# A change to a kernel

A Trainium2 kernel in raw Bass. Each change is traced through the code before it is run; then its result is given, and at the end why.

## The inputs

From the reference program:

~~~python
kernel_name = 'mk_xattn_ffn_d2_seqx_r4_4503e3'
~~~

The reference program's inputs, by name, type and shape:

~~~text
x: float32 [2, 512, 512]
ctx_2048: float32 [2, 1024, 512]
L0_ffn_gate_w: float32 [8, 512]
L0_ffn_w1: float32 [8, 512, 1024]
L0_ffn_w2: float32 [8, 1024, 512]
L0_ffn_w3: float32 [8, 512, 1024]
L1_xattn_Wq: float32 [512, 512]
L1_xattn_bq: float32 [512]
L1_xattn_Wkv: float32 [512, 1024]
L1_xattn_bkv: float32 [1024]
L1_xattn_Wp: float32 [512, 512]
L1_xattn_bp: float32 [512]
L1_ffn_w_gate: float32 [2048, 512]
L1_ffn_w_up: float32 [2048, 512]
L1_ffn_w_down: float32 [512, 2048]
L1_ffn_ln_weight: float32 [2048]
~~~

## The kernel

This version passes the check below. Parts that the changes do not touch are left out, as marked.

~~~python
from contextlib import ExitStack
import concourse.bass as bass
from concourse import mybir
F32 = mybir.dt.float32
BF16 = mybir.dt.bfloat16
F16 = mybir.dt.float16
I16 = mybir.dt.int16
I32 = mybir.dt.int32
U8 = mybir.dt.uint8
ALU = mybir.AluOpType
ACT = mybir.ActivationFunctionType
X = mybir.AxisListType.X
BYTES = {F32: 4, I32: 4, BF16: 2, F16: 2, I16: 2, U8: 1}
P = 128
B, SQ, SK, D = 2, 512, 1024, 512
H, HD = 16, 32
T = B * SQ
NT = T // P
NC = B * SK // P
KC = D // P
E, EH = 8, 1024
EC = EH // P
SLOTS = 2 * T // P + E - 1
FI = 2048
FC = FI // P
UNITS = B * H
QT, KT = SQ // P, SK // P
HALF = KT - QT
WID = [SQ if k < HALF else SQ - P * (k - HALF) for k in range(KT)]
OFF = [sum(WID[:k]) for k in range(KT)]
NP = sum(WID)
KBLK, QBLK = 4, 4
KROW = KBLK * HD
VROW = KROW + 2
QROW = QBLK * HD
K3 = 3 * HD
K2 = 2 * HD
MAGIC = 12582912.0
LN255 = 5.541263545158426
MASKED = -1.0e30
F16_UNIT = 2.0 ** -24
PBUFS, TBUFS = 6, 4
SCALE = float(HD) ** -0.5
LN_EPS, RMS_EPS = 1e-5, 1e-6
SBUFS = 3
CONSTS = 14
LN_STEPS = 3 * NT + 6
R_ASSIGNED, R_SLOTS, R_STEPS = 17, 28, 35
R_FIRST, R_GATHER, R_LAST = R_STEPS + 2 * NT, R_STEPS + 2 * NT + 8, R_STEPS + 4 * NT + 9
LAST_AT = float((SLOTS - 1) * P)
GT = NT // 2
LN_APPLIED = (LN_STEPS + 2 * GT + 6, LN_STEPS + 4 * GT + 12)
LN_BASE = (0, LN_STEPS, 2 * LN_STEPS + 6, 2 * LN_STEPS + 6 + 2 * NT)
X4_TURNS = (13, 15, 17, 19)
HIDDEN_TURNS = (24, 26)
LN_AT, RMS_AT = 8, 20
def at(u):
    return u + 1
def past(u, n):
    return not isinstance(u, int) or u >= n
def within(u, n):
    return not isinstance(u, int) or u < n
def sweep(eng, n, body, tail=1):
    for u in range(2):
        body(u, u, 0, u == 0, u == n - 1)
    pairs = max((n - 2 - tail) // 2, 0)
    if pairs:
        with eng.Fori(1, pairs + 1) as i:
            body(2 * i, 0, i, False, False)
            body(2 * i + 1, 1, i, False, False)
    for u in range(2 + 2 * pairs, n):
        body(u, u % 2, u // 2, False, u == n - 1)
def sweep4(eng, n, body):
    for u in range(4):
        body(u, u, 0, u == 0, u == n - 1)
    with eng.Fori(1, n // 4 - 1) as i:
        for a in range(4):
            body(4 * i + a, a, i, False, False)
    for u in range(n - 4, n):
        body(u, u % 4, u // 4, False, u == n - 1)
def turn_rows(pe, rows, ready, base, turned, copied, banks, ident):
    for t in range(NT):
        pe.wait_ge(ready, base + t + 1)
        if t >= 2:
            pe.wait_ge(copied, t - 1)
        for c in range(KC):
            ins = pe.transpose(banks[t % 2][:, c * P:(c + 1) * P], rows[:, t, c * P:(c + 1) * P], ident)
        ins.then_inc(turned, 1)
def program(nc, x, ctx_in, gate_w, w1, w2, w3, Wq, bq, Wkv, bkv, Wp, bp, w_gate, w_up, w_down, ln_w, out):
    with ExitStack() as stack:
        def sem(name):
            return stack.enter_context(nc.semaphore(name))
        ARENA = 207 * 1024
        arena = stack.enter_context(nc.sbuf_tensor("arena", [P, ARENA], U8))
        scores = stack.enter_context(nc.psum_tensor("scores", [P, 6 * 512], F32))
        bank4, bank5 = scores[:, 2048:2560], scores[:, 2560:3072]
        bank6 = stack.enter_context(nc.psum_tensor("bank6", [P, 512], F32))
        bank7 = stack.enter_context(nc.psum_tensor("bank7", [P, 512], F32))
        class Region:
            def __init__(self, start, end=ARENA):
                self.start, self.at, self.end = start, start, end
            def take(self, dtype, *shape):
                n = BYTES[dtype]
                for s in shape:
                    n *= s
                view = arena[:, self.at:self.at + n].bitcast(dtype)
                self.at += (n + 31) // 32 * 32
                assert self.at <= self.end, "the region is full"
                names = "abcdef"[:len(shape)]
                if len(shape) > 1:
                    sizes = {names[i]: shape[i] for i in range(len(shape))}
                    view = view.rearrange(f"p ({' '.join(names)}) -> p {' '.join(names)}", **sizes)
                return view
        kst_d = nc.dram_tensor("kst_d", (H, K3, B * SK), BF16, kind="Internal").ap()
        qst_d = nc.dram_tensor("qst_d", (H, K3, T), BF16, kind="Internal").ap()
        xs_d = nc.dram_tensor("xs_d", (SLOTS * P, D), F32, kind="Internal").ap()
        tern_d = nc.dram_tensor("tern_d", (3, P, FI * D // P), BF16, kind="Internal").ap()
        v_d = nc.dram_tensor("v_d", (NC, P, D), F32, kind="Internal").ap()
        ys_d = nc.dram_tensor("ys_d", ((SLOTS - 1) * P, D), F32, kind="Internal").ap()
# ... lines 120 to 123 left out
        svrow = keep.take(F32, D)
        idf = keep.take(F32, P)
        idb = keep.take(BF16, P)
        mask_q = keep.take(BF16, P)
# ... lines 128 to 142 left out
        X_IN = 16 * NT // 2
# ... lines 144 to 220 left out
        XT = rm.take(F32, KC, T)
# ... lines 222 to 229 left out
        WCOLS = 4 * D
# ... lines 231 to 236 left out
        WT_AT = ARENA - 2 * 2 * FI * KC
        wT = [Region(WT_AT + w * 2 * FI * KC).take(BF16, FC, KC, P) for w in range(2)]
        rq = Region(base, WT_AT)
        XT3 = rq.take(F32, KC, T)
        wp_sb = rq.take(F32, KC, D)
        bp_row = rq.take(F32, D)
        oh = rq.take(F32, NT, D)
# ... lines 244 to 275 left out
        def last_bank(t):
            return scores[:, t * 512:(t + 1) * 512] if t < 4 else (bank4, bank5, bank6, bank7)[t - 4][:, :]
# ... lines 278 to 294 left out
        def context_parts(u):
            rows = kvrow.rearrange("p b h t c -> p b h (t c)")
            view = rows[:, bass.ds(u // KT, 1), :, bass.ds((u % KT) * KROW, KBLK * HD)]
            return view.rearrange("p b h (c d) -> p (b h) c d", d=HD)
        def by_pe(n):
            return n % TBUFS == TBUFS - 1
        def p16_tile(n):
            i = n % PBUFS
            return p16[i // 2][:, i % 2]
        def pT_tile(n):
            i = n % TBUFS
            return pT[i // 2][:, i % 2]
        def pT_words(n):
            return pT_tile(n).rearrange("p c n -> p (c n)").bitcast(I32)
        def o_bank(t):
            if t in (GT, GT + 1):
                return scores[:, 1024 + (t % 2) * 512:1536 + (t % 2) * 512]
            return (bank6, bank7)[t % 2][:, :]
        def x4_bank(t):
            return ((bank4, bank5), (bank6, bank7))[t // GT][t % 2]
        w_rows = [w_gate, w_up, w_down.rearrange("o (c n) -> (o c) n", n=D)]
        def by_head(row):
            return row.rearrange("p (h d) -> p h d", h=H)
        def each(col, shape):
            return col.rearrange("p (n o) -> p n o", o=1).broadcast_to([P] + shape)
# ... lines 320 to 345 left out
        moe_added = sem("moe_added")
# ... lines 347 to 356 left out
        p_turned, pT_made = sem("p_turned"), sem("pT_made")
        av_done, a_post = sem("av_done"), sem("a_post")
        o_turned, oT_ready, o_proj, o_added = (sem(n) for n in ("o_turned", "oT_ready", "o_proj", "o_added"))
# ... lines 360 to 374 left out
        def _(sp):
            k_rows = kst_d.rearrange("h r n -> (h r) n").rearrange("(m p) n -> p m n", p=P)
            def load_ctx(u):
                if u >= 4:
                    sp.wait_ge(ctx_turned, u - 3)
                    sp.wait_ge(c1_done, u - 3)
                    sp.wait_ge(cr_done, u - 3)
                sp.dma_start(cin[u % 4], ctx_t[u]).then_inc(ctx_loaded[u % 4], 16)
            def load_pieces(u):
                if u >= 2:
                    sp.wait_ge(wpiece_done, u - 1)
                for w in range(3):
                    sp.dma_start(wpiece[u % 2][:, w], w_rows[w][u * P:(u + 1) * P, :]).then_inc(wpiece_loaded[u % 2], 16)
            def load_x(t):
                if t >= 2:
                    sp.wait_ge(ln_step, 2 * (t - 1))
                sp.dma_start(xres[:, t], x_t[:, t]).then_inc(x_loaded[t % 2], 16)
            def store_v(u):
                sp.wait_ge(vf_done, u + 1)
                sp.dma_start(v_d[u], vf[:, u % 2]).then_inc(v_stored[u % 2], 16)
            def turn_k(u):
                sp.wait_ge(krow_ready, u + 1)
                if u >= 2:
                    sp.wait_ge(kst_stored[u % 2], 16 * (u // 2))
                sp.dma_start_transpose(kTbuf[u % 2], krow[u % 2].rearrange("p h c d -> p (h c d)")).then_inc(kT_in[u % 2], 16)
# ... lines 400 to 415 left out
            def stage_turned(u):
                a, k = u % 4, u // 4
                b, h = divmod(u, H)
                if b == 0:
                    sp.wait_ge(qs_step, 4 + 2 * (h // (H // 2)))
                else:
                    sp.wait_ge(ones_set, 11)
                if u >= 4:
                    sp.wait_ge(st_done, KT * (u - 3))
                sp.dma_start_transpose(kA[a], kvrow[:, b, h].rearrange("p t c -> p (t c)")).then_inc(kq_in[a], 16)
                sp.dma_start_transpose(qA[a], qrow[:, b, h].rearrange("p t c -> p (t c)")).then_inc(kq_in[a], 16)
            def stage_copies(u):
                a, k = u % 4, u // 4
                b, h = divmod(u, H)
                sp.wait_ge(kq_in[a], 32 * (k + 1))
                sp.dma_start(kC[a][0:K2], kA[a][0:K2]).then_inc(kq_copied[a], 16)
                sp.dma_start(qC[a][0:K2], qA[a][HD:HD + K2]).then_inc(kq_copied[a], 16)
                if u >= 2:
                    sp.wait_ge(pv_done, 4 * (u - 1))
                sp.dma_start(vst[u % 2][:, :, 0:KROW], kvrow[:, b, h]).then_inc(v_in[u % 2], 16)
# ... lines 436 to 476 left out
            def load_keys(h):
                sp.dma_start(khead[h % 2][0:K3, :], kst_d[h]).then_inc(k_loaded[h % 2], 16)
            def load_queries(h):
                sp.dma_start(qhead[h % 2][0:K3, :], qst_d[h]).then_inc(k_loaded[h % 2], 16)
            sp.wait_ge(moe_added, 3 * NT)
            load_keys(0)
            load_keys(1)
            q_rows = qst_d.rearrange("h r n -> (h r) n").rearrange("(m p) n -> p m n", p=P)
            def stage_q(u):
                sp.wait_ge(kT_in[u % 2], 16 * (NC // 2 + u // 2 + 1))
                if u >= 2:
                    sp.wait_ge(q0_in[u % 2], X_IN + 16 * (u // 2))
                    sp.wait_ge(qst_stored[u % 2], 16 * (u // 2))
                sp.dma_start(qhead[0][0:K3, u * P:(u + 1) * P], qTbuf[u % 4][0:K3, 0]).then_inc(q0_in[u % 2], 16)
                sp.dma_start(q_rows[:, :, u * P:(u + 1) * P], qTbuf[u % 4]).then_inc(qst_stored[u % 2], 16)
# ... lines 492 to 505 left out
            for n in range(H * NT):
                h, t = divmod(n, NT)
                if not by_pe(n):
                    if n >= TBUFS:
                        sp.wait_ge(av_done, n - TBUFS + 1)
                    sp.wait_ge(p_ready, n + 1)
                    sp.dma_start_transpose(pT_tile(n), p16_tile(n).bitcast(F16)).then_inc(pT_in[n % TBUFS], 16)
                if t == NT - 1 and h + 2 < H:
                    sp.wait_ge(s_done, 2 * NT * (h + 1))
                    load_keys(h + 2)
                    load_queries(h + 2)
            sp.wait_ge(a_post, 3 * H)
            sp.dma_start_transpose(wdT.rearrange("p c m n -> p (c m) n"), tern_d[2]).then_inc(wT_in, 16)
            sp.dma_start(lnw, ln_w.partition_broadcast(P)).then_inc(lnw_loaded, 16)
# ... lines 520 to 524 left out
        def _(pool):
            n = 0
            def made(ins):
                nonlocal n
                ins.then_inc(consts_made, 1)
                n += 1
                pool.wait_ge(consts_made, n)
# ... lines 532 to 600 left out
            def load_chunk(g):
                w, c, a = g // 4, g % 4, g % 2
                if w < 2:
                    src = w_rows[w].rearrange("(o p) n -> p o n", p=P)[:, 4 * c:4 * c + 4]
                    pool.dma_start(wchunk[a].rearrange("p (o n) -> p o n", n=D), src).then_inc(w_in[a], 16)
                else:
                    pool.dma_start(wchunk[a], w_down[c * P:(c + 1) * P, :]).then_inc(w_in[a], 16)
            def f(ins):
                ins.then_inc(w_step, 1)
# ... lines 610 to 635 left out
            def stage_v(u, a):
                pool.tensor_copy(vhead[a], vint[:, :, bass.ds(u * HD, HD)]).then_inc(v_staged, 1)
            def make_bias(h, t):
                n = NT * h + t
                i = n % SBUFS
                pool.wait_ge(s_read, 2 * n + 2)
                pool.tensor_scalar(ebias[i], nmx[i][:, 0:1], nmx[i][:, 1:2], LN255, ALU.min, ALU.add).then_inc(bias_ready, 1)
            def bias_head(h):
                for t in range(NT):
                    make_bias(h, t)
                    if t == NT - 2 and 0 < h < H - 1:
                        pool.wait_ge(av_done, 8 * h)
                        stage_v(h + 1, (h + 1) % 2)
            pool.wait_ge(moe_added, 3 * NT)
            pool.wait_ge(v_made, 3 * NC // 4)
            stage_v(0, 0)
# ... lines 652 to 664 left out
        def _(pe):
            pe.wait_ge(consts_made, CONSTS)
            def turn_ctx(u, a, k):
                pe.wait_ge(ctx_loaded[a], 16 * (k + 1))
                if past(u, 2):
                    pe.wait_ge(ctxT_ready, at(u - 2))
                for c in range(KC):
                    ins = pe.transpose((bank6, bank4)[a % 2][:, c * P:(c + 1) * P], cin[a][:, c * P:(c + 1) * P], idf)
                ins.then_inc(ctx_turned, 1)
# ... lines 674 to 693 left out
            def smax(u, b, t, k):
                s = 1024 * (t % 2)
                if t == 0:
                    pe.wait_ge(kq_in[b], 32 * (k + 1))
                if past(u, 1) or t >= 2:
                    pe.wait_ge(max_done, QT * u + t - 1)
                q = qA[b][:, t]
                keys = kA[b].rearrange("p t n -> p (t n)")
                pe.matmul(scores[:, s:s + 512], q, keys[:, 0:512], start=True, stop=True)
                n = (t + 1) * P
                pe.matmul(scores[:, s + 512:s + 512 + n], q, keys[:, 512:512 + n], start=True, stop=False)
                pe.matmul(scores[:, s + 512 + n - P:s + 512 + n], idb, mask_q, start=False, stop=True).then_inc(smax_done, 1)
            def turn_m(u, b):
                pe.wait_ge(m_step, 2 * u + 2)
                view = bank6[:].bitcast(BF16)
                for t in range(QT):
                    ins = pe.transpose(view[K2:K2 + 2, t * P:(t + 1) * P], mparts[:, t, 0:2], idb)
                ins.then_inc(m_turned, 1)
# ... lines 712 to 784 left out
            def turn_xn(t):
                pe.wait_ge(ln_step, LN_APPLIED[t // GT] + t + 1)
                if t >= 2:
                    pe.wait_ge(xT_ready, t if t <= GT + 1 else t + 1)
                bank = (bank4, bank5)[t % 2]
                for c in range(KC):
                    ins = pe.transpose(bank[:, c * P:(c + 1) * P], xn[:, t, c * P:(c + 1) * P], idf)
                ins.then_inc(xn_turned, 1)
            def group_logits(g):
                pe.wait_ge(xT_ready, GT + 1 if g == 0 else NT + 2)
                for c in range(KC):
                    ins = pe.matmul(scores[0:E, g * 512:(g + 1) * 512], gwT[:, c], XT[:, c, g * 512:(g + 1) * 512], start=c == 0, stop=c == KC - 1)
                ins.then_inc(logits_done, 1)
            def turn_logits(g):
                pe.wait_ge(xT_ready, GT + 2 if g == 0 else NT + 3)
                for t in range(g * GT, (g + 1) * GT):
                    ins = pe.transpose(bank7[:, t * E:(t + 1) * E], lgT[0:E, t * P:(t + 1) * P], idf[0:E, 0:E])
                ins.then_inc(logits_done, 1)
            for t in range(GT):
# ... lines 804 to 818 left out
            def turn_slot(u, a, k):
                pe.wait_ge(xs_loaded[a], 16 * (k + a))
                for c in range(KC):
                    ins = pe.transpose(bank6[:, c * P:(c + 1) * P], xsin[a][:, c * P:(c + 1) * P], idf)
                ins.then_inc(xs_turned, 1)
            for t in range(NT):
# ... lines 825 to 829 left out
            pe.wait_ge(r_step, R_LAST)
            for g, bank in enumerate((bank4, bank5)):
                for t in range(4):
                    ins = pe.transpose(bank[:, t * P:(t + 1) * P], ohl[:, 4 * g + t], idf)
                ins.then_inc(oh_turned, 1)
            def slot(u, a, k, first, last):
# ... lines 836 to 846 left out
                if not last:
                    turn_slot(u + 1, 1 - a, k + a)
                for half, bank in enumerate((bank4, bank5)):
                    pe.wait_ge(h_done, 2 * u + half + 1)
                    if first:
                        pe.wait_ge(ohT_ready, half + 1)
                    for c in range(4):
                        ins = pe.transpose(bank[:, c * P:(c + 1) * P], hb[:, (4 * half + c) * P:(4 * half + c + 1) * P], idf)
                    ins.then_inc(h_turned, 1)
                pe.wait_ge(w2_loaded[a], 16 * (k + 1))
                for half, ready in enumerate((hT0_ready, hT1_ready)):
                    pe.wait_ge(ready, at(u))
                    if half == 0 and not first:
# ... lines 860 to 871 left out
            def turn_x(t):
                pe.wait_ge(x3_ready, t + 1)
                if t >= 2:
                    pe.wait_ge(x3T_ready, t - 1)
                for c in range(KC):
                    ins = pe.transpose(scores[:, (t % 2) * 512 + c * P:(t % 2) * 512 + (c + 1) * P], xn3[:, t, c * P:(c + 1) * P], idf)
                ins.then_inc(x3_turned, 1)
            def project_q(u):
                pe.wait_ge(x3T_ready, u + 1)
                if u >= 2:
                    pe.wait_ge(qf_done, u - 1)
                s = 1024 + (u % 2) * 512
                for c in range(KC):
                    ins = pe.matmul(scores[:, s:s + 512], XT3[:, c, u * P:(u + 1) * P], wq_sb[:, c, :], start=c == 0, stop=c == KC - 1)
                ins.then_inc(q_proj, 1)
            for t in range(QT):
                turn_x(t)
            pe.wait_ge(wq_loaded, 32)
            project_q(0)
            project_q(1)
            for t in range(QT, NT):
                turn_x(t)
            for u in range(2, NT):
                project_q(u)
            def a1_scores(n):
                h, t = divmod(n, NT)
                if t == 0:
                    pe.wait_ge(k_loaded[h % 2], 32 * (h // 2 + 1) - 16 * (1 - h % 2))
                if h == 0:
                    pe.wait_ge(q0_in[t % 2], X_IN + 16 * (t // 2 + 1))
                for m in (2 * n, 2 * n + 1):
                    if m >= 2:
                        pe.wait_ge(s_read, m - 1)
                    for j in range(2):
                        s = (m % 2) * 1024 + j * 512
                        ins = pe.matmul(scores[:, s:s + 512], qhead[h % 2][0:K3, t * P:(t + 1) * P], khead[h % 2][0:K3, s:s + 512], start=True, stop=True)
                    ins.then_inc(s_done, 1)
            def a1_turn(n):
                pe.wait_ge(p_ready, n + 1)
                words = p16_tile(n).bitcast(F32)
                for g, bank in enumerate((bank4, bank5)):
                    if n >= TBUFS:
                        pe.wait_ge(pT_made, 2 * (n // TBUFS) - 1 + g)
                    for c in range(4):
                        ins = pe.transpose(bank[:, c * P:(c + 1) * P], words[:, (4 * g + c) * P:(4 * g + c + 1) * P], idf)
                    ins.then_inc(p_turned, 1)
            def a1_pv(n):
                h, t = divmod(n, NT)
                bank = (bank6, bank7)[h % 2]
                if by_pe(n):
                    pe.wait_ge(pT_made, 2 * (n // TBUFS) + 2)
                    pairs = pT_tile(n).rearrange("p c n -> p (c n)").rearrange("p (m q o) -> p m o q", m=NC // 2, o=2)
                    tiles = [pairs[:, c // 2, c % 2] for c in range(NC)]
                else:
                    pe.wait_ge(pT_in[n % TBUFS], 16 * (n // TBUFS + 1))
                    tiles = [pT_tile(n)[:, c] for c in range(NC)]
                if t == 0:
                    pe.wait_ge(v_staged, h + 1)
                    if h >= 2:
                        pe.wait_ge(a_post, 3 * (h - 1))
                for c in range(NC):
                    ins = pe.matmul(bank[:, t * HD:(t + 1) * HD], tiles[c], vhead[h % 2][:, c], start=c == 0, stop=c == NC - 1)
                ins.then_inc(av_done, 1)
            pe.wait_ge(qf_done, NT)
            pe.wait_ge(h_done, 2 * SLOTS)
            for n in range(H * NT + 6):
                if n < H * NT:
                    a1_scores(n)
                if 0 <= n - 3 < H * NT and by_pe(n - 3):
                    a1_turn(n - 3)
                if 0 <= n - 6 < H * NT and by_pe(n - 6):
                    a1_pv(n - 6)
                if 0 <= n - 5 < H * NT and not by_pe(n - 5):
                    a1_pv(n - 5)
            def turn_o(t):
                if t >= 2:
                    pe.wait_ge(oT_ready, t - 1)
                else:
                    pe.wait_ge(moe_added, 3 * NT)
                bank = (bank4, bank5)[t % 2]
                for c in range(KC):
                    ins = pe.transpose(bank[:, c * P:(c + 1) * P], oh[:, t, c * P:(c + 1) * P], idf)
                ins.then_inc(o_turned, 1)
            pe.wait_ge(a_post, 3 * H)
            pe.wait_ge(s_read, 2 * H * NT)
            pe.wait_ge(wp_loaded, 32)
            turn_o(0)
            turn_o(1)
            for t in range(NT):
                if t + 2 < NT:
                    turn_o(t + 2)
                pe.wait_ge(oT_ready, at(t))
                if t in (2, 3, 6, 7):
                    pe.wait_ge(o_added, t - 1 if t < 4 else t - 3)
                for c in range(KC):
                    ins = pe.matmul(o_bank(t), XT3[:, c, t * P:(t + 1) * P], wp_sb[:, c, :], start=c == 0, stop=c == KC - 1)
                ins.then_inc(o_proj, 1)
            def turn_x4(t):
                pe.wait_ge(xq_ready, at(t))
                if t == 0:
                    pe.wait_ge(oT_ready, NT)
                elif t == GT:
                    pe.wait_ge(o_added, NT)
                if t % GT >= 2:
                    pe.wait_ge(x4T_ready, t - 1)
                view = x4_bank(t)[:].bitcast(BF16)
                for c in range(KC):
                    ins = pe.transpose(view[:, c * P:(c + 1) * P], xq4[:, t, c * P:(c + 1) * P], idb)
                ins.then_inc(x4_turned, 1)
            def gate_up(t, q):
                n = 4 * t + q
                if q == 0:
                    pe.wait_ge(x4T_ready, at(t))
                for w, bank in ((0, scores[:, (q % 2) * 512:(q % 2) * 512 + 512]), (1, (bank4, bank5)[q % 2])):
                    if w == 0 and n >= 2:
                        pe.wait_ge(fsilu_done, n - 1)
                    if w == 1 and n >= 2:
                        pe.wait_ge(fh_done, n - 1)
                    if w == 1 and n < 2:
                        pe.wait_ge(x4T_ready, GT)
                    for c in range(KC):
                        ins = pe.matmul(bank[:, 0:512].rearrange("p (o n) -> p o n", n=P), xT4[:, c, t * P:(t + 1) * P],
                                        wT[w][:, 4 * q:4 * q + 4, c, :], start=c == 0, stop=c == KC - 1)
                    ins.then_inc(gu_done, 1)
            def turn_hidden(t):
                pe.wait_ge(hq_ready, at(t))
                if t == 0:
                    pe.wait_ge(o_added, NT)
                for g in range(2):
                    if t:
                        pe.wait_ge(fhT_ready, 2 * (t - 1) + g + 1)
                    view = scores[:, 1024 + g * 512:1536 + g * 512].bitcast(BF16)
                    for c in range(8):
                        ins = pe.transpose(view[:, c * P:(c + 1) * P], hqr[t % 2][:, (8 * g + c) * P:(8 * g + c + 1) * P], idb)
                    ins.then_inc(fh_turned, 1)
# ... lines 1007 to 1009 left out
            for t in range(NT):
                for q in range(4):
                    gate_up(t, q)
                    if 4 * t + q in X4_TURNS:
                        turn_x4(GT + X4_TURNS.index(4 * t + q))
                    if 4 * t + q in HIDDEN_TURNS:
                        turn_hidden(HIDDEN_TURNS.index(4 * t + q))
            pe.wait_ge(wT_in, 48)
            for t in range(NT):
                pe.wait_ge(fhT_ready, 2 * t + 2)
                bank = (bank6, bank7)[t % 2]
                if t >= 2:
                    pe.wait_ge(fout_done, t - 1)
                else:
                    pe.wait_ge(x4T_ready, NT)
                for c in range(FC):
                    ins = pe.matmul(bank[:, :].rearrange("p (c n) -> p c n", n=P), hqT[t % 2][:, c], wdT[:, :, c, :], start=c == 0, stop=c == FC - 1)
                ins.then_inc(fdown_done, 1)
                if t + 2 < NT:
                    turn_hidden(t + 2)
        @block.scalar
        def _(act):
            act.dma_start(wkv, Wkv.rearrange("(k p) n -> p k n", p=P)).then_inc(wkv_loaded, 16)
            act.dma_start(bkv_row, bkv.partition_broadcast(P)).then_inc(wkv_loaded, 16)
            def copy_ctx(u, a):
                if past(u, 2):
                    act.wait_ge(v_proj, at(u - 2))
                act.wait_ge(ctx_turned, at(u))
                act.activation(cT[a % 2].rearrange("p c n -> p (c n)"), (bank6, bank4)[a % 2][:, :], ACT.Copy).then_inc(ctxT_ready, 1)
            def first_part(u, a, j):
                if past(u, 2):
                    act.wait_ge(kT_in[a % 2], 16 * j)
                act.wait_ge(kd_done, at(u))
                act.activation(krow[a % 2][:, :, 0], kd, ACT.Copy).then_inc(kq_done, 1)
            def second_part(u, a):
                act.wait_ge(kqr_done, at(u))
                act.activation(krow[a % 2][:, :, 1], kqr, ACT.Copy).then_inc(kq_done, 1)
            def abs_v(u):
                act.wait_ge(vf_done, u + 1)
                act.wait_ge(vam_step, u + 1)
                act.activation(vabs, vf[:, u % 2], ACT.Abs).then_inc(c2_done, 1)
            def kv_tile(u, a, k, first, last):
# ... lines 1052 to 1059 left out
                act.activation(parts[:, :, 0:3:2], cin[a].rearrange("p (h o d) -> p h o d", h=H, o=1).broadcast_to([P, H, 2, HD]),
                               ACT.Copy).then_inc(c1_done, 1)
                if not first:
                    second_part(u - 1, (a - 1) % 4)
                act.wait_ge(cr_done, at(u))
                act.activation(parts[:, :, 1], by_head(cr), ACT.Copy).then_inc(c2_done, 1)
                if last:
                    std(1)
# ... lines 1068 to 1077 left out
            def std(n):
                act.wait_ge(ln_var, n)
                act.activation(std0, ln_t[:, 0], ACT.Sqrt).then_inc(ln_std, 1)
            act.preload_act_table(ACT.Copy)
            for u in range(NC):
                kv_tile(u, u % 4, u // 4, u == 0, u == NC - 1)
# ... lines 1084 to 1088 left out
            for g in range(2):
                hs = slice(g * H // 2, (g + 1) * H // 2)
                act.activation(parts[:, :, hs, 1], rows[:, :, hs], ACT.Copy).then_inc(kq_done, 1)
            for g in range(2):
                hs = slice(g * H // 2, (g + 1) * H // 2)
                act.wait_ge(qs_step, g + 1)
                act.activation(parts[:, :, hs, 2], rest[:, :, hs], ACT.Copy).then_inc(kq_done, 1)
            for a in range(2):
                act.wait_ge(v_stored[a], 16 * (NC // 2))
            def copy_m(u, b):
                act.wait_ge(m_turned, at(u))
                act.activation(qC[b][K2:K2 + 2].rearrange("p t n -> p (t n)"), bank6[:].bitcast(BF16)[K2:K2 + 2, 0:SQ], ACT.Copy).then_inc(m_ready, 1)
            def att_unit(u, a, k, first, last):
                b = (a + 1) % 4
                for g in range(4):
                    for j in (2 * g, 2 * g + 1):
                        if j == 2 * g and not first:
                            act.wait_ge(p2_done, 4 * (u - 1) + g + 1)
                        act.wait_ge(st_done, KT * u + j + 1)
                        act.activation(eP[:, OFF[j]:OFF[j] + WID[j]], (bank4, bank5)[j % 2][:, 0:WID[j]], ACT.Exp, scale=SCALE).then_inc(exp_done, 1)
                    if not first:
                        act.wait_ge(pv_done, 4 * (u - 1) + g + 1)
# ... lines 1111 to 1113 left out
                    s, e = OFF[2 * g], OFF[2 * g + 1] + WID[2 * g + 1]
                    act.activation(p1[:, s:e], eP[:, s:e], ACT.Copy).then_inc(p1_done, 1)
            copy_m(0, 0)
            sweep4(act, UNITS, att_unit)
            def copy_rows(dst, turned, ready, banks):
                for t in range(NT):
                    act.wait_ge(turned, at(t))
                    act.activation(dst[:, :, t * P:(t + 1) * P], banks[t % 2][:].rearrange("p (c n) -> p c n", c=KC), ACT.Copy).then_inc(ready, 1)
            def turned_row(t):
                act.wait_ge(xn_turned, t + 1)
                act.activation(XT[:, :, t * P:(t + 1) * P], (bank4, bank5)[t % 2][:].rearrange("p (c n) -> p c n", c=KC), ACT.Copy).then_inc(xT_ready, 1)
            def logits_row(g):
                act.wait_ge(logits_done, 2 * g + 1)
                act.activation(lgT[0:E, g * 512:(g + 1) * 512], scores[0:E, g * 512:(g + 1) * 512], ACT.Copy).then_inc(xT_ready, 1)
            act.preload_act_table(ACT.Sqrt)
            act.wait_ge(gw_turned, 1)
            act.activation(gwT.rearrange("p c e -> p (c e)"), bank6[:, 0:KC * E], ACT.Copy).then_inc(xT_ready, 1)
            act.wait_ge(ln_var, 2)
            act.activation(std0[:, 0:GT], ln_t[:, 0, 0:GT], ACT.Sqrt).then_inc(ln_std, 1)
# ... lines 1133 to 1143 left out
            def slot(u, a, k, first, last):
# ... lines 1145 to 1149 left out
                act.wait_ge(h_turned, 2 * u + 1)
                act.activation(hT[:, 0:4].rearrange("p c n -> p (c n)"), bank4[:, :], ACT.Copy).then_inc(hT0_ready, 1)
                if past(u, 2):
                    act.wait_ge(y_stored[a], 16 * k)
                act.wait_ge(y_done, at(u))
                act.activation(yb[a], bank7[:, :], ACT.Copy).then_inc(y_ready, 1)
                if not last:
                    act.wait_ge(y_ready, at(u))
                    act.dma_start(ys_d[bass.ds(u * P, P), :], yb[a]).then_inc(y_stored[a], 16)
            act.preload_act_table(ACT.Silu)
            for g, bank in enumerate((bank4, bank5)):
                act.wait_ge(oh_turned, g + 1)
                act.activation(ohT[:, g * 512:(g + 1) * 512], bank[:, :], ACT.Copy).then_inc(ohT_ready, 1)
            sweep(act, SLOTS, slot)
            def root(n, dst, src):
                act.wait_ge(ln_var, n + 1)
                act.activation(dst, src, ACT.Sqrt).then_inc(ln_std, 1)
            def half(g):
                return slice(g * GT, (g + 1) * GT)
            act.preload_act_table(ACT.Sqrt)
            for g in range(2):
                root(3 + g, std0[:, half(g)], ln_t[:, 0, half(g)])
                act.wait_ge(q_step, 6 * (g + 1))
                for t in range(g * GT, (g + 1) * GT):
                    act.activation(xn3[:, t], xres[:, t], ACT.Identity, scale=ln_t[:, 1, t:t + 1], bias=ln_t[:, 5, t:t + 1]).then_inc(x3_ready, 1)
                for t in range(g * GT, (g + 1) * GT):
                    act.wait_ge(x3_turned, t + 1)
                    act.activation(XT3[:, :, t * P:(t + 1) * P], scores[:, (t % 2) * 512:(t % 2) * 512 + 512].rearrange("p (c n) -> p c n", c=KC), ACT.Copy).then_inc(x3T_ready, 1)
            def exp_tile(n):
                h, t = divmod(n, NT)
                if n >= PBUFS:
                    m = n - PBUFS
                    if by_pe(m):
                        act.wait_ge(p_turned, 2 * (m // TBUFS) + 2)
                    else:
                        act.wait_ge(pT_in[m % TBUFS], 16 * (m // TBUFS + 1))
                if t == 0 and h >= 2:
                    act.wait_ge(a_post, 3 * (h - 1))
                act.wait_ge(bias_ready, n + 1)
                dst, src = p16_tile(n), ssb[n % SBUFS]
                if by_pe(n):
                    dst = dst.rearrange("p (m q o) -> p m o q", q=P, o=2)
                    src = src.rearrange("p (m o q) -> p m o q", q=P, o=2)
                act.activation(dst, src, ACT.Exp, bias=ebias[n % SBUFS], scale=-1.0, accum_out=rsum[h % 2][:, t:t + 1]).then_inc(p_ready, 1)
            def copy_turned(n):
                for g, bank in enumerate((bank4, bank5)):
                    act.wait_ge(p_turned, 2 * (n // TBUFS) + g + 1)
                    if n >= TBUFS and g == 0:
                        act.wait_ge(av_done, n - TBUFS + 1)
                    act.activation(pT_words(n)[:, g * 512:(g + 1) * 512], bank.bitcast(I32), ACT.Copy).then_inc(pT_made, 1)
            act.preload_act_table(ACT.Exp)
            for a in range(2):
                act.wait_ge(kT_in[a], 16 * (NC // 2 + NT // 2))
            for n in range(H * NT + 2):
                if n < H * NT:
                    exp_tile(n)
                if n >= 2 and by_pe(n - 2):
                    copy_turned(n - 2)
            copy_rows(XT3, o_turned, oT_ready, (bank4, bank5))
            root(5, std0[:, half(0)], ln_t[:, 0, half(0)])
            def copy_x4(t):
                act.wait_ge(x4_turned, at(t))
                act.activation(xT4[:, :, t * P:(t + 1) * P], x4_bank(t)[:].bitcast(BF16)[:, 0:KC * P].rearrange("p (c n) -> p c n", c=KC),
                               ACT.Copy).then_inc(x4T_ready, 1)
            def copy_hidden(t):
                if t >= 2:
                    act.wait_ge(fdown_done, t - 1)
                for g in range(2):
                    act.wait_ge(fh_turned, 2 * t + g + 1)
                    act.activation(hqT[t % 2][:, 8 * g:8 * g + 8].rearrange("p c n -> p (c n)"),
                                   scores[:, 1024 + g * 512:1536 + g * 512].bitcast(BF16), ACT.Copy).then_inc(fhT_ready, 1)
            def square(t):
                act.wait_ge(fh_done, 4 * t + 4)
                act.activation(squares, hball[:, t], ACT.Square, accum_out=ssq[:, t:t + 1]).then_inc(fsq_done, 1)
            for t in range(GT):
                copy_x4(t)
            act.preload_act_table(ACT.Silu)
            for t in range(NT):
                for q in range(4):
                    n = 4 * t + q
                    if n - 1 in X4_TURNS:
                        copy_x4(GT + X4_TURNS.index(n - 1))
                    if n - 1 in HIDDEN_TURNS:
                        copy_hidden(HIDDEN_TURNS.index(n - 1))
                    act.wait_ge(gu_done, 2 * n + 1)
                    if n >= 4:
                        act.wait_ge(fh_done, n - 3)
                    act.activation(sgb[:, q * 512:(q + 1) * 512], scores[:, (q % 2) * 512:(q % 2) * 512 + 512], ACT.Silu, scale=gscale[:, 0, t:t + 1]).then_inc(fsilu_done, 1)
                    if n == LN_AT:
                        root(6, std0[:, half(1)], ln_t[:, 0, half(1)])
                    if n == RMS_AT:
                        root(7, std0[:, half(0)], fsm[:, 0, half(0)])
# ... lines 1242 to 1248 left out
        def _(dve):
            def rsqrt(var, std, tmp, ready, step, n):
                dve.wait_ge(ready[0], ready[1])
                for ins in (lambda: dve.reciprocal(tmp[:, 1], std),
                            lambda: dve.tensor_tensor(tmp[:, 2], var, tmp[:, 1], ALU.mult),
                            lambda: dve.tensor_tensor(tmp[:, 3], tmp[:, 2], std, ALU.add),
                            lambda: dve.reciprocal(tmp[:, 4], tmp[:, 3]),
                            lambda: dve.tensor_scalar(tmp[:, 1], tmp[:, 4], 2.0, None, ALU.mult)):
                    ins().then_inc(step, 1)
                    n += 1
                    dve.wait_ge(step, n)
                return n
            def tile_stats(j, t, more=0):
                dve.bn_stats(stats[:, t], xres[:, t]).then_inc(ln_step, 1)
                dve.wait_ge(ln_step, LN_BASE[j] + more + 2 * t + 1)
                dve.bn_aggr(mv[:, t], stats[:, t]).then_inc(ln_step, 1)
            def norm_group(dst, g):
                gs, tmp = slice(g * GT, (g + 1) * GT), ln_t[:, :, g * GT:(g + 1) * GT]
                n = LN_APPLIED[g] - 6 + g * GT
                dve.wait_ge(ln_step, n)
                dve.tensor_scalar(tmp[:, 0], mv[:, gs, 1], LN_EPS, None, ALU.add).then_inc(ln_var, 1)
                dve.wait_ge(ln_var, 2 + g)
                n = rsqrt(tmp[:, 0], std0[:, gs], tmp, (ln_std, 2 + g), ln_step, n)
                dve.scalar_tensor_tensor(tmp[:, 5], mv[:, gs, 0], -1.0, tmp[:, 1], ALU.mult, ALU.mult).then_inc(ln_step, 1)
                dve.wait_ge(ln_step, n + 1)
                for t in range(g * GT, (g + 1) * GT):
                    dve.tensor_scalar(dst[:, t], xres[:, t], ln_t[:, 1, t:t + 1], ln_t[:, 5, t:t + 1], ALU.mult, ALU.add).then_inc(ln_step, 1)
            def less_first_part(u, a):
                dve.wait_ge(kq_done, 2 * u + 1)
                dve.wait_ge(kd_done, at(u))
                dve.tensor_tensor(kqr, kd, krow[a % 2][:, :, 0], ALU.subtract).then_inc(kqr_done, 1)
            def third_part(u, a):
                dve.wait_ge(kq_done, 2 * u + 2)
                dve.wait_ge(kqr_done, at(u))
                dve.tensor_tensor(krow[a % 2][:, :, 2], kqr, krow[a % 2][:, :, 1], ALU.subtract).then_inc(krow_ready, 1)
# ... lines 1284 to 1325 left out
            def widen(u):
                dve.wait_ge(c2_done, 2 * u + 3 if u < NC - 1 else 2 * NC)
                dve.wait_ge(vam_step, u + 1)
                dve.tensor_tensor(vam, vabs, vam, ALU.max).then_inc(vam_step, 1)
# ... lines 1330 to 1361 left out
            def take_max(u, t):
                s = 1024 * (t % 2)
                dve.wait_ge(smax_done, QT * u + t + 1)
                if t == 0 and past(u, 1):
                    dve.wait_ge(m_step, 2 * u)
                dve.reduce_max(mx[:, t:t + 1], scores[:, s:s + 512 + (t + 1) * P], X).then_inc(max_done, 1)
            def split_m(u, first):
                dve.wait_ge(max_done, QT * u + QT)
                if not first:
                    dve.wait_ge(m_turned, at(u - 1))
                dve.tensor_scalar(mparts[:, :, 0], mx, -1.0, None, ALU.mult).then_inc(m_step, 1)
                dve.wait_ge(m_step, 2 * u + 1)
                dve.scalar_tensor_tensor(mparts[:, :, 1], mx, -1.0, mparts[:, :, 0], ALU.mult, ALU.subtract).then_inc(m_step, 1)
            def rest_of_p(u, g):
                s, e = OFF[2 * g], OFF[2 * g + 1] + WID[2 * g + 1]
                dve.wait_ge(p1_done, 4 * u + g + 1)
                dve.tensor_tensor(p2[:, s:e], eP[:, s:e], p1[:, s:e], ALU.subtract).then_inc(p2_done, 1)
            def finish_unit(u, first):
                dve.wait_ge(pv_done, 4 * u + 4)
                if not first:
                    dve.wait_ge(o_done, at(u - 1))
                dve.tensor_reduce(osum, bank7[:, 0:4 * 97].rearrange("p (t c) -> p t c", t=QT)[:, :, 0:K3].rearrange("p t (c d) -> p t d c", d=HD),
                                  X, ALU.add).then_inc(oread_done, 1)
                dve.reciprocal(rl, bank7[:, 96:4 * 97:97]).then_inc(oread_done, 1)
                dve.wait_ge(oread_done, 2 * u + 2)
                dve.tensor_tensor(oatt.rearrange("p b h t d -> p (b h) t d")[:, bass.ds(u, 1)].rearrange("p u t d -> p (u t) d"),
                                  osum, each(rl, [QT, HD]), ALU.mult).then_inc(o_done, 1)
# ... lines 1389 to 1424 left out
            def r(ins):
                nonlocal n
                ins.then_inc(r_step, 1)
                n += 1
                dve.wait_ge(r_step, n)
# ... lines 1430 to 1494 left out
            def copy_slot(u, a):
                dve.wait_ge(xs_turned, at(u))
                dve.tensor_copy(xsT[a].rearrange("p c n -> p (c n)"), bank6[:, :]).then_inc(xsT_ready, 1)
            def slot(u, a, k, first, last):
                for half in range(2):
                    if not first:
                        dve.wait_ge(h_turned, 2 * (u - 1) + half + 1)
                    dve.wait_ge(silu_done, 2 * u + half + 1)
                    dve.wait_ge(up_done, 4 * u + 2 * half + 2)
                    dve.tensor_tensor(hb[:, half * 512:half * 512 + 512], scores[:, 1024 + half * 512:1536 + half * 512],
                                      sg[:, half * 512:half * 512 + 512], ALU.mult).then_inc(h_done, 1)
                if not last:
                    copy_slot(u + 1, 1 - a)
                dve.wait_ge(h_turned, 2 * u + 2)
                dve.tensor_copy(hT[:, 4:8].rearrange("p c n -> p (c n)"), bank5[:, :]).then_inc(hT1_ready, 1)
            copy_slot(0, 0)
            sweep(dve, SLOTS, slot)
            for t in range(NT):
                dve.wait_ge(gathered[t // 2], 64)
                for j in range(2):
                    if j:
                        dve.wait_ge(moe_added, 2 * t + 1)
                    dve.scalar_tensor_tensor(xres[:, t], grow[2 * t + j], wm[j][:, t:t + 1], xres[:, t], ALU.mult, ALU.add).then_inc(moe_added, 1)
            n = 0
            def q(ins):
                nonlocal n
                ins.then_inc(q_step, 1)
                n += 1
                dve.wait_ge(q_step, n)
            for g in range(2):
                gs = slice(g * GT, (g + 1) * GT)
                for t in range(g * GT, (g + 1) * GT):
                    dve.wait_ge(last_done, t + 1)
                    dve.wait_ge(moe_added, 2 * NT + t)
                    dve.tensor_tensor(xres[:, t], last_bank(t), xres[:, t], ALU.add).then_inc(moe_added, 1)
                    dve.wait_ge(moe_added, 2 * NT + t + 1)
                    tile_stats(2, t)
                dve.wait_ge(ln_step, LN_BASE[2] + 2 * (g + 1) * GT)
# ... lines 1533 to 1571 left out
            def finish_head(h, a):
                bank = (bank6, bank7)[a]
                dve.wait_ge(av_done, 8 * (h + 1))
                dve.reciprocal(rrec, rsum[a]).then_inc(a_post, 1)
                dve.wait_ge(a_post, 3 * h + 1)
                dve.scalar_tensor_tensor(otmp, bank[:, 0:NT * HD].rearrange("p (t d) -> p t d", t=NT), 1.0 / F16_UNIT, each(rrec, [NT, HD]),
                                         ALU.mult, ALU.mult).then_inc(a_post, 1)
                dve.wait_ge(a_post, 3 * h + 2)
                dve.tensor_tensor(oh[:, :, bass.ds(h * HD, HD)], otmp,
                                  svrow[:, bass.ds(h * HD, HD)].rearrange("p (o d) -> p o d", o=1).broadcast_to([P, NT, HD]), ALU.mult).then_inc(a_post, 1)
            dve.wait_ge(q_step, 6 * NT + 12)
            for n in range(H * NT):
# ... lines 1584 to 1588 left out
            def add_o(t):
                dve.wait_ge(o_proj, at(t))
                dve.wait_ge(bp_added, at(t))
                dve.tensor_tensor(xres[:, t], o_bank(t), xres[:, t], ALU.add).then_inc(o_added, 1)
                dve.wait_ge(o_added, at(t))
                tile_stats(3, t)
            n = 0
            def s(ins):
                nonlocal n
                ins.then_inc(f_step, 1)
                n += 1
                dve.wait_ge(f_step, n)
            def half(g):
                return slice(g * GT, (g + 1) * GT)
            def inverse_root(var, std, tmp, gs, ready):
                dve.wait_ge(ln_std, ready + 1)
                s(dve.reciprocal(tmp[:, 1, gs], std))
                s(dve.tensor_tensor(tmp[:, 2, gs], var, tmp[:, 1, gs], ALU.mult))
                s(dve.tensor_tensor(tmp[:, 3, gs], tmp[:, 2, gs], std, ALU.add))
                s(dve.reciprocal(tmp[:, 4, gs], tmp[:, 3, gs]))
                s(dve.tensor_scalar(tmp[:, 1, gs], tmp[:, 4, gs], 2.0, None, ALU.mult))
            def norm_variance(g):
                gs = half(g)
                dve.wait_ge(ln_step, LN_BASE[3] + 2 * (g + 1) * GT)
                dve.tensor_scalar(ln_t[:, 0, gs], mv[:, gs, 1], LN_EPS, None, ALU.add).then_inc(ln_var, 1)
                dve.wait_ge(ln_var, 6 + g)
            def norm_rows(g):
                nonlocal n
                gs = half(g)
                inverse_root(ln_t[:, 0, gs], std0[:, gs], ln_t, gs, 5 + g)
                s(dve.scalar_tensor_tensor(ln_t[:, 5, gs], mv[:, gs, 0], -1.0, ln_t[:, 1, gs], ALU.mult, ALU.mult))
                for t in range(g * GT, (g + 1) * GT):
                    dve.tensor_scalar(xn4[:, t], xres[:, t], ln_t[:, 1, t:t + 1], ln_t[:, 5, t:t + 1], ALU.mult, ALU.add).then_inc(f_step, 1)
                n += GT
                dve.wait_ge(f_step, n)
            def row_scales(g):
                gs = half(g)
                s(dve.tensor_reduce(am4[:, gs], xn4[:, gs], X, ALU.max, apply_absolute_value=True))
                s(dve.tensor_scalar(sx4[:, gs], am4[:, gs], 1e-5, None, ALU.max))
                s(dve.reciprocal(sr4[:, gs], sx4[:, gs]))
                s(dve.tensor_scalar(am4[:, gs], sr4[:, gs], 127.0, None, ALU.mult))
                s(dve.tensor_scalar(sr4[:, gs], sx4[:, gs], 1.0 / 127.0, None, ALU.mult))
                for w in range(2):
                    s(dve.tensor_scalar(gscale[:, w, gs], sr4[:, gs], wst[:, 2, w:w + 1], None, ALU.mult))
            def quantize_rows(t):
                s(dve.tensor_scalar(xn4[:, t], xn4[:, t], am4[:, t:t + 1], MAGIC, ALU.mult, ALU.add))
                dve.tensor_scalar(xq4[:, t], xn4[:, t], MAGIC, None, ALU.subtract).then_inc(xq_ready, 1)
            hm = fsm[:, 6]
            def hidden_max(t):
                dve.wait_ge(fy_done, at(t))
                dve.tensor_reduce(hm[:, t:t + 1], hball[:, t], X, ALU.max, apply_absolute_value=True).then_inc(fmax_done, 1)
            def hidden_variance(g):
                gs = half(g)
                dve.wait_ge(fsq_done, (g + 1) * GT)
                dve.tensor_scalar(fsm[:, 0, gs], ssq[:, gs], 1.0 / FI, RMS_EPS, ALU.mult, ALU.add).then_inc(ln_var, 1)
                dve.wait_ge(ln_var, 8 + g)
            def hidden_scales(g):
                gs = half(g)
                inverse_root(fsm[:, 0, gs], std0[:, gs], fsm, gs, 7 + g)
                dve.wait_ge(fmax_done, (g + 1) * GT)
                s(dve.tensor_tensor(fsm[:, 7, gs], fsm[:, 1, gs], hm[:, gs], ALU.mult))
                s(dve.tensor_scalar(fsm[:, 8, gs], fsm[:, 7, gs], 1e-5, None, ALU.max))
                s(dve.reciprocal(fsm[:, 9, gs], fsm[:, 8, gs]))
                s(dve.scalar_tensor_tensor(fsm[:, 10, gs], fsm[:, 9, gs], 127.0, fsm[:, 1, gs], ALU.mult, ALU.mult))
                s(dve.tensor_scalar(fsm[:, 11, gs], fsm[:, 8, gs], 1.0 / 127.0, wst[:, 2, 2:3], ALU.mult, ALU.mult))
            def quantize_hidden(t):
                s(dve.tensor_scalar(hball[:, t], hball[:, t], fsm[:, 10, t:t + 1], MAGIC, ALU.mult, ALU.add))
                if t >= 2:
                    dve.wait_ge(fh_turned, 2 * (t - 1))
                else:
                    dve.wait_ge(x4_turned, NT)
                dve.tensor_scalar(hqr[t % 2], hball[:, t], MAGIC, None, ALU.subtract).then_inc(hq_ready, 1)
            def add_down(t):
                dve.wait_ge(fdown_done, at(t))
                dve.scalar_tensor_tensor(xres[:, t], (bank6, bank7)[t % 2][:, :], fsm[:, 11, t:t + 1], xres[:, t], ALU.mult, ALU.add).then_inc(fout_done, 1)
# ... lines 1664 to 1708 left out
_INS = ["x", "ctx_2048", "L0_ffn_gate_w", "L0_ffn_w1", "L0_ffn_w2", "L0_ffn_w3", "L1_xattn_Wq", "L1_xattn_bq", "L1_xattn_Wkv",
        "L1_xattn_bkv", "L1_xattn_Wp", "L1_xattn_bp", "L1_ffn_w_gate", "L1_ffn_w_up", "L1_ffn_w_down", "L1_ffn_ln_weight"]
def kernel(**inputs):
# ... lines 1712 to 1716 left out
    for name in _INS:
        a = np.ascontiguousarray(inputs[name])
        arrays[f"in_{name}"] = a
        args.append(nc.dram_tensor(f"in_{name}", a.shape, mybir.dt.from_np(a.dtype), kind="ExternalInput").ap())
    args.append(nc.dram_tensor("out_0", (B, SQ, D), F32, kind="ExternalOutput").ap())
# ... lines 1722 to 1724 left out
~~~

## The check

Each version is built for the chip and then run in the instruction-level simulator with its race detector on. The run must end, and the outputs must be finite and agree with the reference within bounds. A version can fail by a data race, a semaphore race, a deadlock, NaN or inf, wrong values, a read of memory that it has not written, or a refusal by the build. The simulator fills memory that was never written with NaN and refuses most reads of bytes that still belong to an earlier tile.

## Change 1, to the kernel above

~~~diff
--- before.py
+++ after.py
@@ -53,6 +53,7 @@
 LN_BASE = (0, LN_STEPS, 2 * LN_STEPS + 6, 2 * LN_STEPS + 6 + 2 * NT)
 X4_TURNS = (13, 15, 17, 19)
 HIDDEN_TURNS = (24, 26)
+O_TURNS = [NT * (4 * c + 5) + 4 for c in range(KC - 1)]
 LN_AT, RMS_AT = 8, 20
 def at(u):
     return u + 1
@@ -906,12 +907,21 @@
                         s = (m % 2) * 1024 + j * 512
                         ins = pe.matmul(scores[:, s:s + 512], qhead[h % 2][0:K3, t * P:(t + 1) * P], khead[h % 2][0:K3, s:s + 512], start=True, stop=True)
                     ins.then_inc(s_done, 1)
+            def turn_o(c):
+                pe.wait_ge(a_post, 3 * 4 * (c + 1))
+                pe.wait_ge(pT_made, 2 * min(8 * c + 9, H * NT // TBUFS))
+                for g, bank in enumerate((bank4, bank5)):
+                    for t in range(4):
+                        ins = pe.transpose(bank[:, t * P:(t + 1) * P], oh[:, 4 * g + t, c * P:(c + 1) * P], idf)
+                    ins.then_inc(o_turned, 1)
             def a1_turn(n):
                 pe.wait_ge(p_ready, n + 1)
                 words = p16_tile(n).bitcast(F32)
                 for g, bank in enumerate((bank4, bank5)):
                     if n >= TBUFS:
                         pe.wait_ge(pT_made, 2 * (n // TBUFS) - 1 + g)
+                    if n + 1 in O_TURNS:
+                        pe.wait_ge(oT_ready, 2 * O_TURNS.index(n + 1) + g + 1)
                     for c in range(4):
                         ins = pe.transpose(bank[:, c * P:(c + 1) * P], words[:, (4 * g + c) * P:(4 * g + c + 1) * P], idf)
                     ins.then_inc(p_turned, 1)
@@ -939,28 +949,17 @@
                     a1_scores(n)
                 if 0 <= n - 3 < H * NT and by_pe(n - 3):
                     a1_turn(n - 3)
+                if n in O_TURNS:
+                    turn_o(O_TURNS.index(n))
                 if 0 <= n - 6 < H * NT and by_pe(n - 6):
                     a1_pv(n - 6)
                 if 0 <= n - 5 < H * NT and not by_pe(n - 5):
                     a1_pv(n - 5)
-            def turn_o(t):
-                if t >= 2:
-                    pe.wait_ge(oT_ready, t - 1)
-                else:
-                    pe.wait_ge(moe_added, 3 * NT)
-                bank = (bank4, bank5)[t % 2]
-                for c in range(KC):
-                    ins = pe.transpose(bank[:, c * P:(c + 1) * P], oh[:, t, c * P:(c + 1) * P], idf)
-                ins.then_inc(o_turned, 1)
-            pe.wait_ge(a_post, 3 * H)
             pe.wait_ge(s_read, 2 * H * NT)
             pe.wait_ge(wp_loaded, 32)
-            turn_o(0)
-            turn_o(1)
+            turn_o(KC - 1)
             for t in range(NT):
-                if t + 2 < NT:
-                    turn_o(t + 2)
-                pe.wait_ge(oT_ready, at(t))
+                pe.wait_ge(oT_ready, 2 * KC - 1 + t // 4)
                 if t in (2, 3, 6, 7):
                     pe.wait_ge(o_added, t - 1 if t < 4 else t - 3)
                 for c in range(KC):
@@ -969,7 +968,7 @@
             def turn_x4(t):
                 pe.wait_ge(xq_ready, at(t))
                 if t == 0:
-                    pe.wait_ge(oT_ready, NT)
+                    pe.wait_ge(oT_ready, 2 * KC)
                 elif t == GT:
                     pe.wait_ge(o_added, NT)
                 if t % GT >= 2:
@@ -1200,12 +1199,18 @@
             act.preload_act_table(ACT.Exp)
             for a in range(2):
                 act.wait_ge(kT_in[a], 16 * (NC // 2 + NT // 2))
+            def copy_o(c):
+                for g, bank in enumerate((bank4, bank5)):
+                    act.wait_ge(o_turned, 2 * c + g + 1)
+                    act.activation(XT3[:, c, g * 512:(g + 1) * 512], bank, ACT.Copy).then_inc(oT_ready, 1)
             for n in range(H * NT + 2):
                 if n < H * NT:
                     exp_tile(n)
+                if n + 1 in O_TURNS:
+                    copy_o(O_TURNS.index(n + 1))
                 if n >= 2 and by_pe(n - 2):
                     copy_turned(n - 2)
-            copy_rows(XT3, o_turned, oT_ready, (bank4, bank5))
+            copy_o(KC - 1)
             root(5, std0[:, half(0)], ln_t[:, 0, half(0)])
             def copy_x4(t):
                 act.wait_ge(x4_turned, at(t))
~~~

### Trace

1. Hunks in order.
 - `O_TURNS` is new: KC = 4 and NT = 8, so `8*(4c+5)+4` for c = 0, 1, 2 gives [44, 76, 108].
 - PE gains `turn_o(c)`. It waits on `a_post` and `pT_made`, transposes column chunk c of `oh` into `bank4` and `bank5`, and increments `o_turned` twice.
 - `a1_turn` gains a wait on `oT_ready` for tiles 43, 75 and 107.
 - The PE loop calls `turn_o` at n = 44, 76 and 108, between `a1_turn(n - 3)` and the pv calls.
 - The old `turn_o(t)` and its waits (`oT_ready` t-1, `moe_added` 3*NT, `a_post` 3*H) go. `turn_o(3)` follows the loop, and the projection waits on `oT_ready` 7 + t//4.
 - `turn_x4(0)` waits for `oT_ready` 8 as `2 * KC`.
 - ACT gains `copy_o(c)`, which copies `bank4`/`bank5` to `XT3[:, c, ...]`. It is called at n = 43, 75 and 107 and after the loop, replacing `copy_rows`.

2. Is chunk c of `oh` complete when read? `finish_head(h)` writes columns 32h to 32h+31 and brings `a_post` to 3(h+1). Chunk 0 is columns 0 to 127, heads 0 to 3, so `a_post` must be 12. The line is `pe.wait_ge(a_post, 3 * 4 * (c + 1))`: 12, 24, 36, 48. The last increment of each head is on the write of `oh`, which waits for the head's two earlier ones. The read is ordered.

3. Can PE wait for ever at n = 44 on `a_post` 12? `finish_head(3)` waits for `av_done` 32. pv(31) is a by_pe tile and is issued at n = 37, so PE has already issued it. The DVE loop placing `finish_head` is partly left out (`read_scores` too). ACT's `exp_tile(40)`, however, has t = 0 and h = 5 and already waits for `a_post` 12. The score slots `ssb[n % SBUFS]` are three, so refilling tile 40's slot with tile 43 must follow exp 40. PE has issued scores through 44 by then. The new wait asks for nothing later than the existing one does.

4. Who holds `bank4` and `bank5` when `turn_o(0)` writes them? The by_pe tiles are 3, 7, 11, and so on, with index k = n//4. PE issues `a1_turn(4k+3)` at loop trip 4k+6: tile 3 at 6, tile 35 at 38, tile 39 at 42, tile 43 at 46. At trip 44, the banks' last writer is therefore the turn of tile 39, k = 9.

 ACT reads them in `copy_turned(39)`, whose two activations raise `pT_made` from 18 to 19 and then to 20. An overwrite needs `pT_made` 19 before `bank4` and 20 before `bank5`.

 The new line is `pe.wait_ge(pT_made, 2 * min(8 * c + 9, H * NT // TBUFS))`. For c = 0 that is 2*9 = 18, which counts copies of k = 0 to 8 only, through tile 35. `a1_turn(39)` itself already waited for `2*9 - 1 + 1 = 18` before writing `bank5`, so at trip 44 the new wait adds nothing.

5. Does another wait order `copy_turned(39)` before `turn_o(0)`? PE's instructions between trips 42 and 44 are:
 - Trip 42, after the turn: pv(37), which waits on `pT_in`.
 - Trip 43: scores 43, then pv(38), again a `pT_in` wait; neither is a `pT_made` wait.
 - Trip 44: scores 44, which waits for `s_read` 87 and 88. Then `turn_o(0)`. pv(39), with the wait for `pT_made` 20, comes only at trip 45.

 The `s_read` 88 wait says DVE has read both halves of scores tile 43. Through the three slots that implies exp 40 is finished. ACT's program order is exp 40, exp 41, then `copy_turned(39)` (ACT trip n = 41, since n - 2 = 39), then exp 42. Exp 40 lies before the copy, so its completion does not show the copy has run.

 The `a_post` 12 wait reaches back to pv(31) and `av_done` 32, which needs only `pT_made` 16. Nothing there covers tile 39 either.

6. Does ACT's side close it? `copy_o(0)` sits at ACT trip 43, after `copy_turned(39)`. But it waits on PE's `o_turned`; PE does not wait on it before writing. The new `oT_ready` waits in `a1_turn(43)` guard the opposite hand-over, from the chunk copy to the next turn. So PE's transposes of `oh` into `bank4` and `bank5` are unordered with ACT's reads of tile 39's turned words. The Trainium skill's PSUM page says a TensorE write and a ScalarE read on one bank and quadrant at once raise a collision and are not arbitrated.

7. The other chunks. At trip 76 the last turn is tile 71 at trip 74, k = 17, so 36 is needed; the line gives 2*17 = 34. At trip 108 it is tile 103, k = 25, needing 52; the line gives 50. After the loop, `turn_o(3)` has min(33, 32) = 32, so 64, which does cover tile 127. The shortfall is in the three early chunks.

8. Could the waits hang? ACT at trip 43 waits for `o_turned` 1 and 2 after exp 43. PE reaches `turn_o(0)` once `s_read` is 88, `a_post` 12 and `pT_made` 18, all due before exp 43 is needed. `a1_turn(43)` waits for `oT_ready` 1 and 2, supplied by `copy_o(0)`, before `copy_turned(43)` at ACT trip 45. No cycle appears in the printed lines.

9. `XT3` early reuse: ACT writes `XT3` at trip 43, while its earlier readers are `project_q`. PE waits `qf_done` NT before the attention loop, and ACT's scores come from that loop. The old readers are finished. Projection tile t < 4 needs `oT_ready` 7 (c = 3, g = 0) and t >= 4 needs 8; `2 * KC - 1 + t // 4` gives exactly those.

10. Removed waits: `moe_added` 3*NT stood before the old first two turns, but the banks have long attention use in front, following `qf_done`. `a_post` 48 returns as `turn_o(3)`'s own wait. Operands are fp32 transposes into PSUM from SBUF and ScalarE copies out of 512 columns, all legal.

11. Weighing: the only fault found is the bank hand-over at trips 44, 76 and 108, where the wait is one by_pe tile short. If PE runs ahead, tile 39's words would also be overwritten and values would go wrong, but the unordered write and read of `bank4` and `bank5` come first. The forecast is a data race on PSUM between PE's `turn_o(0)` and ACT's `copy_turned(39)`.

Verdict before the run: it fails with a data race (chance of passing: 4 in 100).

### Result

The version failed with a data race.

~~~text
PsumBankConflict: PSUM bank conflict (core 0): PE WRITE(scores) and the earlier Activation READ(scores) both use PSUM bank 4, partitions 0-31, and nothing orders them: the earlier instruction is Activation instruction #776 and engine PE is only synchronized with Activation instructions through #774.
Prior Instruction I-9402 : ACT Activation wait:S[av_done]>=36 out=[dt.int32@arena_set+43264:[[52992, 128], [1, 512]]] in=[dt.int32@scores_set+2048:[[3072, 128], [1, 512]], 0, 1, 0] func=ActivationFunctionType.Copy  update:S[pT_made]++1
Current Instruction I-5153 :  PE Matmult wait:S[pT_made]>=18 out=[dt.float32@scores_set+2048:[[3072, 128], [1, 128]]] in=[dt.float32@arena_set+8704:[[52992, 128], [1, 128]], dt.float32@arena_set+16152:[[52992, 128], [1, 128]]] start_tensor_calc=True stop_tensor_calc=True is_transpose=True tile_size=(128, 128) tile_position=(0, 0) 
~~~

## Trying a fix

Step 4 found this: PE's `pT_made` 18 before `turn_o(0)` omits tile 39. ACT #776, waiting `av_done` 36, is its `bank4` copy; PE knows only #774. Steps 5 to 7 hold. A repair must count 20, 36 and 52 at the shared wait, keeping 64 after the loop.

~~~diff
--- before.py
+++ after.py
@@ -910,5 +910,5 @@
             def turn_o(c):
                 pe.wait_ge(a_post, 3 * 4 * (c + 1))
-                pe.wait_ge(pT_made, 2 * min(8 * c + 9, H * NT // TBUFS))
+                pe.wait_ge(pT_made, 2 * min(8 * c + 10, H * NT // TBUFS))
                 for g, bank in enumerate((bank4, bank5)):
                     for t in range(4):
~~~

Counts 20, 36, 52 and 64 cover both bank copies of tiles 39, 71, 103 and 127. At trip 44 the copy of tile 39 needs `av_done` 36, reached by the pv calls at trip 41, so no cycle appears. The new risk is a longer PE wait; a hidden overlap of `XT3` with attention buffers in left-out lines remains possible, but no printed line suggests one. Chance of passing: 90 in 100.

The patched version passed the check.

The run confirms that the four counts give a clean order, including the capped 64 after the loop; the patched version was not run on a chip. The patch cures the fault and keeps the early chunk turns. It orders slightly more than the fault needs: the shared wait holds the `bank4` transposes until the `bank5` copy is done too. A wait per bank inside the `for g, bank` loop of `turn_o`, for 19 before `bank4` and 20 before `bank5` at trip 44, would give the missing order as well (not run).

## Why change 1 failed

The deciding rule comes from the message: one engine's write and another engine's earlier read of one PSUM bank and quadrant need an order. The Trainium skill's PSUM page agrees. A TensorE write against a ScalarE read of one bank and quadrant is not arbitrated and raises an error, so on the chip the two would collide whenever they overlap in time (not run).

Before the change, `turn_o(0)` came after the whole loop, so PE's own `a1_pv(127)` had already waited for `pT_made` 64.

The trace in hindsight. The forecast was right. Step 4 decided it by counting tile 39 as the last turn.

Step 5 inferred from three slots, with `read_scores` not printed at all, that PE knows of exp 40 but not of the copy. The result settles the part that mattered: PE is synchronized through #774 while the copy is #776. That fits exp 40, exp 41, then the copy, though the message does not name #774. Step 8's finding of no cycle and step 9's counts for `XT3` are borne out by the patched version, which differs in the one wait.

To carry over. When a new writer borrows PSUM banks inside a software-pipelined loop, find by trip number the last tile written to those banks and check that the new wait, or another chain of waits that the writer has already passed, covers that tile's evacuation and not only the one before it.
